# A change to a kernel

A Trainium2 kernel in raw Bass. Each change is traced through the code before it is run; then its result is given, and at the end why.

## The inputs

The reference program's inputs, by name, type and shape:

~~~text
x: float32 [3125, 64]
src: int32 [100000]
dst: int32 [100000]
edge_attr_32: float32 [100000, 32]
L0_gnn_u: float32 [64, 32]
L0_gnn_W1: float32 [160, 32]
L0_gnn_b1: float32 [32]
L0_gnn_W2: float32 [32, 32]
L0_gnn_b2: float32 [32]
L0_gnn_W3: float32 [32, 32]
L0_gnn_b3: float32 [32]
L0_gnn_W4: float32 [160, 32]
L0_gnn_b4: float32 [32]
L0_gnn_W5: float32 [32, 32]
L0_gnn_b5: float32 [32]
L0_gnn_W6: float32 [32, 64]
L0_gnn_b6: float32 [64]
L1_gnn_Wq0: float32 [64, 64]
L1_gnn_bq0: float32 [64]
L1_gnn_Wk0: float32 [64, 64]
L1_gnn_bk0: float32 [64]
L1_gnn_Wv0: float32 [64, 64]
L1_gnn_bv0: float32 [64]
L1_gnn_Ws0: float32 [64, 64]
L1_gnn_bs0: float32 [64]
L1_gnn_ln0_g: float32 [64]
L1_gnn_ln0_b: float32 [64]
L1_gnn_Wq: float32 [3, 64, 64]
L1_gnn_bq: float32 [3, 64]
L1_gnn_Wk: float32 [3, 64, 64]
L1_gnn_bk: float32 [3, 64]
L1_gnn_Wv: float32 [3, 64, 64]
L1_gnn_bv: float32 [3, 64]
L1_gnn_Ws: float32 [3, 64, 64]
L1_gnn_bs: float32 [3, 64]
L1_gnn_ln_g: float32 [3, 64]
L1_gnn_ln_b: float32 [3, 64]
L2_gnn_W1: float32 [4, 4]
L2_gnn_W2: float32 [16, 16]
L2_gnn_epsilons: float32 [4]
L2_gnn_mlp1_w: float32 [16, 128]
L2_gnn_mlp1_b: float32 [16]
L2_gnn_mlp2_w: float32 [6, 16]
L2_gnn_mlp2_b: float32 [6]
L3_gnn_attn_w: float32 [128, 1]
L3_gnn_lin_w: float32 [64, 128]
L3_gnn_lin_b: float32 [64]
~~~

## The kernel

This version passes the check below. Parts that the changes do not touch are left out, as marked.

~~~python
from contextlib import ExitStack, contextmanager
import numpy as np
import concourse.bass as bass
from concourse import mybir
from concourse.alu_op_type import AluOpType as ALU
F32 = mybir.dt.float32
I32 = mybir.dt.int32
U32 = mybir.dt.uint32
BF16 = mybir.dt.bfloat16
ACT = mybir.ActivationFunctionType
AX = mybir.AxisListType
ds = bass.ds
P = 128
N = 3125
F = 64
M = 32
# ... lines 17 to 21 left out
BLK = 512
NB = 50
QE = NB * BLK
EP = 4 * QE
T = EP // P
QT = T // 4
ST = BLK // P
PAD_NODE = N
ND5 = 5
HI = 25
XW = 126
LOW = 128
# ... lines 34 to 37 left out
PB = 8
# ... lines 39 to 46 left out
class Steps:
    def __init__(self, eng, sem, base=0):
        self.eng, self.sem, self.base, self.n = eng, sem, base, 0
    def mark(self, ins):
        ins.then_inc(self.sem, 1)
        self.n += 1
    def do(self, ins):
        self.mark(ins)
        self.eng.wait_ge(self.sem, self.base + self.n)
class Phase:
# ... lines 57 to 59 left out
    def sb(self, name, shape, dt=F32):
        return self.ctx.enter_context(self.nc.sbuf_tensor(f"{self.name}_{name}", shape, dt))
    def ps(self, name, shape, dt=F32):
        return self.ctx.enter_context(self.nc.psum_tensor(f"{self.name}_{name}", shape, dt))
    def sem(self, name):
        self.sems.append(self.nc.alloc_semaphore(f"{self.name}_{name}"))
        return self.sems[-1]
# ... lines 67 to 71 left out
        ph = Phase(nc, ctx, name)
# ... lines 73 to 75 left out
def chunked(dram, lo=0, hi=NP):
# ... lines 77 to 91 left out
def setup_phase(nc, io, dram, keep):
    with phase(nc, "su") as ph:
# ... lines 94 to 122 left out
        last_in, zeroed, got_rows, idx_ready, copied = (ph.sem(n) for n in ("last_in", "zeroed", "got_rows", "idx_ready", "copied"))
        stored, dv, po, first_ready, spread = (ph.sem(n) for n in ("stored", "dv", "po", "first_ready", "spread"))
# ... lines 125 to 214 left out
        def _(dve):
# ... lines 216 to 248 left out
            for b in range(4):
                w = min(8, NC - 8 * b)
                of = pp[:, b, 0:F * w].rearrange("p (c f) -> p c f", f=F)
# ... lines 252 to 293 left out
def message_phase(nc, io, dram, keep):
    with phase(nc, "ms") as ph:
# ... lines 296 to 303 left out
        st_src = [ph.sb(f"st_src{u}", [P, ST, 4], I32) for u in range(2)]
# ... lines 305 to 308 left out
        sums = [ph.sb(f"sums{u}", [ND5 * HI, 4 * PB, LOW]) for u in range(2)]
        fold = ph.sb("fold", [ND5 * HI, HI])
        got_s = [ph.sb(f"got_s{u}", [P, ST, 4, M]) for u in range(2)]
        first_rows = [ph.sb(f"first_rows{u}", [P, ST, 4, M]) for u in range(2)]
        of_dst = [ph.sb(f"of_dst{u}", [P, BLK]) for u in range(2)]
# ... lines 314 to 317 left out
        cont = [ph.sb(f"cont{u}", [P, BLK]) for u in range(2)]
        gate = [ph.sb(f"gate{u}", [P, BLK]) for u in range(2)]
        run_sum = [ph.sb(f"run_sum{u}", [P, BLK]) for u in range(2)]
        run_max = [ph.sb(f"run_max{u}", [P, BLK]) for u in range(2)]
        out_t = ph.sb("out_t", [P, ST, 4, 2 * M])
        p1, p23, pts, pd = (ph.ps(n, [P, BLK]) for n in ("p1", "p23", "pts", "pd"))
        pc = [ph.ps(f"pc{k}", [P, 4, LOW]) for k in range(4)]
        wz, weights, staged, generated, binned, evicted, folded = (ph.sem(n) for n in (
            "wz", "weights", "staged", "generated", "binned", "evicted", "folded"))
# ... lines 327 to 333 stand in the diff
        seq_in = [ph.sem(f"seq_in{u}") for u in range(2)]
        got = [[ph.sem(f"got{u}_{i}") for i in range(ST)] for u in range(2)]
        block = ph.block()
        attr_d = io["edge_T"]
        seq_d = io["dst_seq"]
        spread_d = dram["spread"][0:EP, :].rearrange("(q b i p) f -> q b p i f", q=4, b=NB, i=ST)
# ... lines 340 to 347 left out
        def _(sp):
# ... lines 349 to 358 left out
            def load(b, at, u):
                for q in range(4):
                    sp.dma_start(first_rows[u][:, :, q, :], spread_d[q, b]).then_inc(rows_in[u], 16)
                sp.dma_start(attr[u][:, :], attr_d[:, ds(at, BLK)]).then_inc(attr_in[u], 16)
                for q in range(4):
                    sp.dma_start(seq[u][M * q:M * q + M, :],
                                 seq_d[q:q + 1, ds(at, BLK + 1)].to_broadcast([M, BLK + 1])).then_inc(seq_in[u], 16)
            load(0, 0, 0)
            load(1, BLK, 1)
            at, done, banks, step = (sp.alloc_register(n) for n in ("edges_loaded", "blocks_done", "banks_out", "steps_out"))
# ... lines 369 to 372 left out
            with sp.Fori(0, CB // 2):
                for u in range(2):
# ... lines 375 to 382 left out
                    sp.wait_ge(masked, blocks)
                    sp.wait_ge(rows_turned, blocks)
                    load(blocks + 1, sp.snap(at), u)
                    sp.wait_ge(evicted, n_out)
                    for lo, hi in ((0, 112), (112, ND5 * HI)):
                        sp.dma_start(prefix[lo:hi, ds(first, 4 * PB), :], sums[u][lo:hi, :, :]).then_inc(sums_st[u], 16)
            for b in range(CB + 2, NB):
                sp.wait_ge(multiplied, b - 1)
                sp.wait_ge(masked, b - 1)
                sp.wait_ge(rows_turned, b - 1)
# ... lines 393 to 397 left out
        def _(pool):
# ... lines 399 to 401 left out
            def body(it):
                for u in range(2):
                    pool.reg_add(turn, turn, 1)
                    now = pool.snap(turn)
                    pool.wait_ge(wz, 1)
                    pool.wait_ge(staged, now)
                    pool.wait_ge(mm1, now)
                    for i in range(ST):
                        for q in range(4):
                            pool.indirect_dma_start(
                                got_s[u][:, i, q, :], None, dram["table_src"],
                                bass.IndirectOffsetOnAxis(st_src[u][:, i, q:q + 1].bitcast(U32), 0)).then_inc(got[u][i], 16)
# ... lines 414 to 416 left out
        def _(dve):
# ... lines 418 to 420 left out
            dve.sem_inc(evicted, 8)
            dve.wait_ge(dv, 1)
# ... lines 423 to 429 stand in the diff
            dve.memset(run_max[1][:, :], 0.0).then_inc(ds0, 1)
            dve.wait_ge(ds0, 1)
            def stage(b, u):
                dve.tensor_copy(st_src[u][:, :, :].rearrange("p i q -> p q i"),
                                keep["src"][:, :].rearrange("p (q t) -> p q t", q=4)[:, :, ds(b * ST, ST)]).then_inc(staged, 1)
# ... lines 435 to 443 left out
            def evict(b, u, k, free):
                if k == 0:
                    dve.wait_ge(sums_st[u], free)
                for h in range(2):
                    j = 2 * k + h
                    dve.wait_ge(binned, PB * b + j + 5)
                    for g in range(2):
                        at = 4 * j + 2 * g
                        dve.wait_ge(evicted, 2 * (PB * b + j) + g + 8)
                        base = sums[u][:, at - 1:at, :] if at else sums[1 - u][:, 4 * PB - 1:4 * PB, :]
                        dve.tensor_tensor(sums[u][:, at:at + 2, :], pc[j % 4][0:ND5 * HI, 2 * g:2 * g + 2, :],
# ... lines 455 to 461 stand in the diff
                dve.tensor_tensor_scan(of_dst[u][:, :], cont[u][:, :], pd[:, :], of_dst[1 - u][:, BLK - 1:BLK],
                                       ALU.mult, ALU.add).then_inc(spread, 1)
                dve.wait_ge(spread, b + 1)
            def add(b, u):
                dve.wait_ge(spread, b + 1)
                dve.wait_ge(mm1, b + 3)
                dve.tensor_tensor(hin[:, :], p1[:, :], of_dst[u][:, :], ALU.add).then_inc(added, 1)
            def scans(b, u):
                dve.wait_ge(act3, b + 1)
                dve.tensor_tensor_scan(run_sum[u][:, :], cont[u][:, :], h3[:, :], run_sum[1 - u][:, BLK - 1:BLK],
                                       ALU.mult, ALU.add)
                dve.tensor_tensor_scan(run_max[u][:, :], gate[u][:, :], h3[:, :], run_max[1 - u][:, BLK - 1:BLK],
                                       ALU.add, ALU.max).then_inc(scanned, 1)
                dve.wait_ge(scanned, b + 1)
# ... lines 476 to 501 left out
            s.do(dve.tensor_reduce(fold[:, :], keep["ident"][0:ND5 * HI, 0:ND5 * HI].rearrange("p (d h) -> p h d", h=HI), AX.X, ALU.add))
# ... lines 503 to 505 left out
        def _(pe):
            pe.sem_inc(mm1, 2)
            pe.wait_ge(weights, 16 * 24)
            def turn_rows(b, u, it):
                pe.wait_ge(rows_in[u], it * 64 + 64)
                for i in range(ST):
                    ins = pe.transpose(pd[:, P * i:P * i + P], first_rows[u][:, i, :, :].rearrange("p q m -> p (q m)"),
                                       keep["ident"][:, :])
                ins.then_inc(rows_turned, 1)
# ... lines 515 to 525 left out
            pe.sem_inc(binned, 4)
            turn_rows(0, 0, 0)
            def body(it, counting, last):
                for u in range(2):
# ... lines 530 to 532 left out
                    if not (last and u == 1):
                        pe.wait_ge(spread, b + 1)
# ... lines 535 to 539 left out
                    for i in range(ST):
                        pe.wait_ge(got[u][i], it * 64 + 64)
# ... lines 542 to 553 left out
                    pe.wait_ge(scanned, b + 1)
# ... lines 555 to 557 left out
                    ins.then_inc(turned, 1)
            loop(pe, body)
            pe.wait_ge(dv, 3)
            pe.wait_ge(act1, NB)
            pe.matmul(p1[:, 0:HI], sums[1][:, 4 * PB - 1, :], fold[:, :], start=True, stop=True).then_inc(folded, 1)
        @block.scalar
        def _(act):
            act.wait_ge(weights, 16 * 24)
            act.sem_inc(turned_out, 1)
            def body(it):
# ... lines 568 to 574 stand in the diff
                    act.wait_ge(mm2, b + 1)
                    act.activation(h2[:, :], p23[:, :], ACT.Relu, bias=b2[:, 0:1]).then_inc(act2, 1)
                    act.wait_ge(mm3, b + 1)
                    act.activation(h3[:, :], p23[:, :], ACT.Identity, bias=b3[:, 0:1]).then_inc(act3, 1)
                    act.wait_ge(turned, b + 1)
                    for of, lo in ((pts, 0), (p23, M)):
                        ins = act.activation(out_t[:, :, :, lo:lo + M],
                                             of[:, :].rearrange("p (i q m) -> p i q m", i=ST, q=4), ACT.Copy)
                    ins.then_inc(turned_out, 1)
                    act.wait_ge(turned_out, b + 2)
                    for q in range(4):
                        act.dma_start(quarter[q, b], out_t[:, :, q, :]).then_inc(out_st, 16)
# ... lines 587 to 594 stand in the diff
    w = {k: ph.sb(f"ln_{k}", [P, NC]) for k in ("mean", "var", "dev", "rstd")}
    w["mid"] = ph.sb("ln_mid", [P, NC, F]) if mid is None else mid
    w["square"] = ph.sb("ln_square", [P, NC, F]) if square is None else square
    w["has_var"], w["has_dev"] = ph.sem("ln_has_var"), ph.sem("ln_has_dev")
# ... lines 599 to 612 left out
def node_phase(nc, io, dram, keep):
    with phase(nc, "nd") as ph:
# ... lines 615 to 631 left out
        loaded, got, joined, turned, copied, mm, acted, dv, rows_in = (ph.sem(n) for n in (
# ... lines 633 to 636 left out
        def _(sp):
            for q, e in enumerate(ends):
                sp.dma_start(edge_rows[:, q, :], dram["runs"][e:e + 1, :].to_broadcast([P, 2 * M])).then_inc(rows_in, 16)
# ... lines 640 to 649 left out
        def _(pool):
            for c in range(NC):
                pool.indirect_dma_start(runs[:, c, :], None, dram["runs"],
                                        bass.IndirectOffsetOnAxis(keep["last_idx"][:, c:c + 1].bitcast(U32), 0)).then_inc(got, 16)
# ... lines 654 to 725 left out
class Softmax:
    def __init__(self, nc, ph, dram, l, ring, buffers, unroll, ahead, counts=False):
        self.l, self.ring, self.buffers, self.unroll, self.ahead, self.counts = l, ring, buffers, unroll, ahead, counts
# ... lines 729 to 734 left out
        self.sums = ph.sb("sums", [P, NP])
# ... lines 736 to 753 left out
    def loop(self, eng, body):
# ... lines 755 to 758 left out
        turns = (NC - self.ahead) // self.unroll
# ... lines 760 to 766 left out
    def load(self, sp):
# ... lines 768 to 780 left out
        def again(k):
            sp.reg_add(used, used, NS)
            sp.reg_add(done, done, 1)
            n_used, n_done = sp.snap(used), sp.snap(done)
# ... lines 785 to 854 left out
    def scalar_even(self, act, c, g):
        act.wait_ge(self.turned_es, c * NG + g + 1)
        to, of = self.group(g)
# ... lines 858 to 896 left out
    def vector_odd(self, dve, c, g):
        dve.wait_ge(self.turned_es, c * NG + g + 1)
        to, of = self.group(g)
# ... lines 900 to 912 left out
def conv_phase(nc, io, dram, keep, l):
    with phase(nc, f"c{l}") as ph:
# ... lines 915 to 922 left out
        sm.dv = ph.sem("peak_steps")
        v, pa, flat = sm.v, sm.pa, sm.flat
        hT = sm.esT[:, :, :].rearrange("p k n -> p (k n)")
        (blank, loaded, turned, copied, mm, acted, staged, scored, dv) = (ph.sem(n) for n in (
            "blank", "loaded", "turned", "copied", "mm", "acted", "staged", "scored", "dv"))
# ... lines 928 to 1048 left out
            def body(c, i):
                def peak(b):
                    if sm.has(c + 2):
                        sm.vector_peak(dve, c + 2, i + 2, b, of_pair, scored)
                def logs(hf):
                    if l == 0 and sm.has(c + 3):
                        sm.vector_logs(dve, c + 3, hf)
                sm.vector_odd(dve, c, 1)
                peak(0)
                sm.vector_odd(dve, c, 3)
                peak(1)
                logs(0)
                sm.vector_odd(dve, c, 5)
                peak(2)
                peak(3)
                if sm.has(c + 2):
                    sm.vector_neg(dve, c + 2, i + 2)
                logs(1)
                sm.vector_out(dve, c, i)
                if l == 0 and sm.has(c + 4):
                    sm.vector_counts(dve, c + 4)
# ... lines 1070 to 1088 left out
        def _(act):
            act.wait_ge(mm, 1)
            act.activation(qT[:, :], flat[:, 0:NP], ACT.Copy, scale=float(F) ** -0.5).then_inc(acted, 1)
            act.wait_ge(mm, 2)
            act.activation(kT[:, :], flat[:, 0:NP], ACT.Copy).then_inc(acted, 1)
            act.wait_ge(acted, 1)
            def stage(c, i):
                act.activation(q_st[i % 3][:, :], qT[:, ds(c * P, P)], ACT.Copy).then_inc(staged, 1)
# ... lines 1097 to 1103 left out
            def body(c, i):
                sm.scalar_even(act, c, 0)
                if l == 0 and sm.has(c + 3):
                    sm.scalar_logs(act, c + 3)
                sm.scalar_even(act, c, 2)
                if sm.has(c + 3):
                    act.wait_ge(scored, (c + 1) * NS)
                    stage(c + 3, i + 3)
                if sm.has(c + 1):
                    sm.scalar_exp(act, c + 1, i + 1, 0)
                sm.scalar_even(act, c, 4)
                sm.scalar_even(act, c, 6)
                if sm.has(c + 1):
                    sm.scalar_exp(act, c + 1, i + 1, 1)
# ... lines 1118 to 1122 left out
H16 = F // D4
WS = 2 * H16 + F
SB = 8
# ... lines 1126 to 1131 stand in the diff
        xT, yT, zT = (ph.sb(n, [F, NP]) for n in ("xT", "yT", "zT"))
        w1c = ph.sb("w1c", [F, D4])
        same = ph.sb("same", [F, H16])
        w1x, w2x = ph.sb("w1x", [F, D4, H16]), ph.sb("w2x", [F, F])
        mix = ph.sb("mix", [F, 2 * H16 + F])
# ... lines 1137 to 1139 left out
        zero, loaded, turned, copied, mm, rooted, dv, stored, spread = (ph.sem(n) for n in (
# ... lines 1141 to 1144 left out
        def _(sp):
            for d in range(D4):
                sp.dma_start(w1c[H16 * d:H16 * d + H16, :], io["L2_gnn_W1"][d:d + 1, :].to_broadcast([H16, D4])).then_inc(loaded, 16)
            sp.dma_start(mix[:, 0:H16], io["mlp1_T"][0:F, :]).then_inc(loaded, 16)
            sp.dma_start(mix[:, H16:2 * H16], io["mlp1_T"][F:2 * F, :]).then_inc(loaded, 16)
            sp.wait_ge(zero, 1)
            for d in range(D4):
                lo = H16 * d
                sp.dma_start(w2x[lo:lo + H16, lo:lo + H16], io["L2_gnn_W2"]).then_inc(loaded, 16)
            sp.wait_ge(copied, 4)
            sp.dma_start(chunked(dram["sheaf_src"]), src_tab[:, :, :]).then_inc(stored, 16)
            sp.dma_start(chunked(dram["table_dst"]), dst_tab[:, :, :]).then_inc(stored, 16)
            sp.wait_ge(stored, 32)
        @block.gpsimd
        def _(pool):
            pool.wait_ge(copied, 4)
            spread_to_edges(pool, dram, keep, dst_tab, heads, stored, spread)
        @block.tensor
        def _(pe):
            for c in range(NC):
                ins = pe.transpose(pt[0:F, P * c:P * c + P], keep["x"][:, c, :], keep["ident"][:, :])
            ins.then_inc(turned, 1)
            pe.wait_ge(loaded, 16 * 10)
            pe.wait_ge(dv, 2)
            for n, (weight, of) in enumerate(((w1x[:, :, :].rearrange("p k f -> p (k f)"), xT), (w2x[:, :], yT))):
                pe.wait_ge(copied, n + 1)
# ... lines 1171 to 1174 left out
            pe.wait_ge(copied, 3)
# ... lines 1176 to 1182 left out
        def _(dve):
            dve.memset(w2x[:, :], 0.0).then_inc(zero, 1)
            s = Steps(dve, dv)
            dve.tensor_copy(mix[:, 2 * H16:2 * H16 + F], keep["ident"][0:F, 0:F])
            s.do(dve.tensor_reduce(same[:, :], keep["ident"][0:F, 0:F].rearrange("p (d f) -> p f d", d=D4), AX.X, ALU.add))
# ... lines 1188 to 1190 left out
            dve.wait_ge(turned, 1)
            dve.tensor_copy(xT[:, :], pt[0:F, 0:NP]).then_inc(copied, 1)
            for n, to in enumerate((yT, zT)):
                dve.wait_ge(mm, n + 1)
                dve.tensor_copy(to[:, :], pt[0:F, 0:NP]).then_inc(copied, 1)
# ... lines 1196 to 1199 left out
            dve.tensor_copy(src_tab[:, :, 0:2 * H16], out[:, :, 0:2 * H16])
            dve.tensor_tensor(src_tab[:, :, 2 * H16:WS], out[:, :, 2 * H16:WS], keep["dis"][:, :].rearrange("p (c o) -> p c o", o=1).to_broadcast([P, NC, F]), ALU.mult)
            dve.tensor_copy(dst_tab[:, :, 0:H16], out[:, :, H16:2 * H16])
# ... lines 1203 to 1211 stand in the diff
        bias1 = ph.sb("bias1", [P, 1])
        bias2 = ph.sb("bias2", [P, 6])
        w2 = ph.sb("w2", [P, 48])
        zin = ph.sb("zin", [P, TB, M])
# ... lines 1216 to 1228 left out
        msg = ph.sb("msg", [P, TB, F])
# ... lines 1230 to 1233 left out
        pd = ph.ps("pd", [P, SBLK])
        pp = ph.ps("pp", [P, 512])
# ... lines 1236 to 1245 stand in the diff
        sums_d = dram["sums"].rearrange("(q b i p) f -> q b p i f", q=4, b=HB, i=SB)
        spread_d = dram["spread"][0:EP, :].rearrange("(q b i p) f -> q b p i f", q=4, b=HB, i=SB)
# ... lines 1248 to 1259 stand in the diff
        def _(sp):
            for k in range(8):
                sp.dma_start(bias1[H16 * k:H16 * k + H16, :], column(io["L2_gnn_mlp1_b"])).then_inc(loaded, 16)
            sp.dma_start(bias2[:, :], row(io["mlp2_b"]).to_broadcast([P, 6])).then_inc(loaded, 16)
            sp.wait_ge(zero, 1)
            for k in range(8):
# ... lines 1266 to 1275 stand in the diff
            sp.reg_mov(at, SBLK)
            sp.reg_mov(done, 0)
            sp.reg_mov(masks, 0)
# ... lines 1279 to 1289 stand in the diff
                again(1)
                again(0)
            again(1)
        @block.gpsimd
# ... lines 1294 to 1300 stand in the diff
                pool.wait_ge(staged, now)
                pool.wait_ge(messaged, now)
# ... lines 1303 to 1310 stand in the diff
            dve.memset(w2[:, :], 0.0).then_inc(zero, 1)
            dve.memset(got_s[0][:, :, :], 0.0)
            dve.memset(zin[:, :, :], 0.0)
# ... lines 1314 to 1323 left out
            dve.tensor_copy(brow[:, :].rearrange("p (m k) -> p m k", k=6),
                            bias2[0:1, :].rearrange("p (o k) -> p o k", o=1).to_broadcast([1, SB * 8, 6]))
# ... lines 1326 to 1342 stand in the diff
                flat_dots, flat_rn = (t[:, :, :, :].rearrange("p m k u -> p (m k) u") for t in (dots, rn))
                def each_row(t):
                    return t[:, :, :].rearrange("p m k -> p (m k)").rearrange("p (n o) -> p n o", o=1).to_broadcast([P, 2 * MT, 4])
                s.mark(dve.tensor_tensor(cross[:, :, :], low[:, :, 0:6:5], low[:, :, 3:4].to_broadcast([P, MT, 2]), ALU.mult))
# ... lines 1347 to 1363 left out
                dve.sem_inc(sized, 1)
# ... lines 1365 to 1369 left out
                dve.sem_inc(used, 1)
                both = q[:, :, :, :, :].rearrange("p (t v) k u r -> p t v (k u r)", v=2)
                ORDER = (0, 1, 3, 2)
                for a in range(4):
                    at = 4 * ORDER[a]
# ... lines 1375 to 1381 left out
                m4 = msg[:, :, :].rearrange("p t (a h) -> p t a h", a=4)
                t4 = term[:, :, :].rearrange("p t (a h) -> p t a h", a=4)
                for k in range(4):
# ... lines 1385 to 1391 stand in the diff
                dve.sem_inc(messaged, 1)
            stage(0, 1)
            stage(1, 0)
            s = Steps(dve, dv)
# ... lines 1396 to 1424 stand in the diff
                ins.then_inc(rows_turned, 1)
            def hidden_and_entries(n, u):
                loops = is_block(n, 0)
                if not loops:
                    pe.wait_ge(spread, n)
                    for h in range(2):
                        pe.matmul(pz[:, 4 * h:4 * h + 4, :].rearrange("p i n -> p (i n)"), keep["ident"][:, :],
                                  of_dst[u][:, 512 * h:512 * h + 512], start=True, stop=False)
                    pe.wait_ge(zined, n)
                for i in range(SB):
                    ins = pe.matmul(pz[:, i, :], zin[:, 4 * i:4 * i + 4, :].rearrange("p t f -> p (t f)"), keep["ident"][:, :],
                                    start=loops, stop=loops or i % 4 == 3)
                ins.then_inc(zed, 1)
                pe.wait_ge(hidden, n + 1)
                if not loops:
                    pe.wait_ge(filled, n * 5)
                pe.matmul(pp[:, 0:SB * 48], ones[:, :], brow[:, :], start=True, stop=False)
                for i in range(SB):
# ... lines 1443 to 1465 stand in the diff
                        to_scan(j + 2)
                    pe.wait_ge(copied, n * 4 + j - 3)
# ... lines 1468 to 1483 stand in the diff
            def entries_out(n):
                act.wait_ge(parred, n + 1)
                if not is_block(n, 0):
                    act.wait_ge(used, n)
                act.activation(low[:, :, :], entries, ACT.Copy).then_inc(filled, 1)
                act.activation(basis[:, :, 0, 0, 1:4], entries[:, :, 0:3], ACT.Copy).then_inc(filled, 1)
                act.activation(basis[:, :, 0, 1, 2:4], entries[:, :, 3:5], ACT.Copy).then_inc(filled, 1)
                act.activation(basis[:, :, 1, 1, 1], entries[:, :, 3], ACT.Copy, scale=-1.0).then_inc(filled, 1)
                act.activation(basis[:, :, 1, 0, 2], entries[:, :, 5], ACT.Copy, scale=-1.0).then_inc(filled, 1)
            hide(0)
# ... lines 1494 to 1508 stand in the diff
                    act.wait_ge(backed, n * 4 + j - 3)
                    act.activation(out_t[:, 4 * h:4 * h + 4, 2 * k:2 * k + 2, :],
                                   pout[:, :].rearrange("p (i k f) -> p i k f", i=4, k=2), ACT.Copy).then_inc(copied, 1)
# ... lines 1512 to 1518 stand in the diff
        agg = ph.sb("agg", [P, NC, F])
        edge_rows = ph.sb("edge_rows", [P, 3, F])
# ... lines 1521 to 1524 left out
        loaded, got, dv, lowered, grew, tanhed = (ph.sem(n) for n in ("loaded", "got", "dv", "lowered", "grew", "tanhed"))
# ... lines 1526 to 1528 left out
        def _(sp):
            for q, e in enumerate(ends):
                sp.dma_start(edge_rows[:, q, :], dram["sums"][e:e + 1, :].to_broadcast([P, F])).then_inc(loaded, 16)
            sp.dma_start(coeff[:, :], row(io["L2_gnn_epsilons"]).to_broadcast([P, D4])).then_inc(loaded, 16)
        @block.gpsimd
        def _(pool):
            for c in range(NC):
                pool.indirect_dma_start(agg[:, c, :], None, dram["sums"],
                                        bass.IndirectOffsetOnAxis(keep["last_idx"][:, c:c + 1].bitcast(U32), 0)).then_inc(got, 16)
        @block.vector
        def _(dve):
# ... lines 1540 to 1545 left out
            dve.wait_ge(got, 16 * NC)
# ... lines 1547 to 1572 left out
def attention_phase(nc, io, dram, keep, out):
    with phase(nc, "at") as ph:
# ... lines 1575 to 1585 left out
        sm.dv = ph.sem("peak_steps")
        v, pa, flat = sm.v, sm.pa, sm.flat
        (loaded, turned, copied, mm, low_made, relued, scored, dv, joined, back, normed, done) = (ph.sem(n) for n in (
            "loaded", "turned", "copied", "mm", "low_made", "relued", "scored", "dv", "joined", "back", "normed", "done"))
# ... lines 1590 to 1618 left out
            def body(c, i):
                for g in (0, 1, 2):
                    sm.turn(pe, keep["ident"][:, :], c, i, g)
                for g in (3, 4, 5, 6):
                    sm.apply(pe, c, i, g - 3)
                    sm.turn(pe, keep["ident"][:, :], c, i, g)
                for g in (4, 5, 6):
                    sm.apply(pe, c, i, g)
# ... lines 1627 to 1637 left out
        def _(dve):
# ... lines 1639 to 1663 left out
            def body(c, i):
                more = sm.has(c + 2)
                for b in range(NS):
                    if more:
                        prepare(c + 2, i + 2, b)
                    if b < 3:
                        sm.vector_odd(dve, c, 2 * b + 1)
                    if more and b:
                        peak(c + 2, i + 2, b - 1)
                if more:
                    peak(c + 2, i + 2, NS - 1)
                    sm.vector_neg(dve, c + 2, i + 2)
                sm.vector_out(dve, c, i)
# ... lines 1677 to 1680 left out
            dve.sem_inc(joined, 1)
            dve.wait_ge(back, 1)
            dve.tensor_copy(catT[:, :], flat[:, 0:NP]).then_inc(copied, 1)
# ... lines 1684 to 1689 left out
            dve.sem_inc(normed, 1)
        @block.scalar
        def _(act):
            act.wait_ge(mm, 1)
            act.wait_ge(copied, 2)
            act.activation(src_low[:, :], flat[:, 0:N], ACT.Copy, scale=SLOPE).then_inc(low_made, 1)
            def relu(c, i, h):
                lo, hi = HALVES[h]
                act.activation(sm.xs[i % 4][:, lo:hi], src_all[:, lo:hi], ACT.Relu,
                               bias=col[:, ds(c, 1)] if type(c) is not int else col[:, c:c + 1]).then_inc(relued, 1)
# ... lines 1700 to 1704 left out
            def body(c, i):
                sm.scalar_even(act, c, 0)
                sm.scalar_even(act, c, 2)
                if sm.has(c + 1):
                    sm.scalar_exp(act, c + 1, i + 1, 0)
                sm.scalar_even(act, c, 4)
                if sm.has(c + 3):
                    relu(c + 3, i + 3, 0)
                sm.scalar_even(act, c, 6)
                if sm.has(c + 1):
                    sm.scalar_exp(act, c + 1, i + 1, 1)
                if sm.has(c + 3):
                    relu(c + 3, i + 3, 1)
            sm.loop(act, body)
            norm_scalar(act, w, 1)
def program(nc, io, out):
    def scratch(name, shape, dt=F32):
        return nc.dram_tensor(name, shape, dt, kind="Internal").ap()
    dram = {
        "table_src": scratch("table_src", (NP, M)), "table_dst": scratch("table_dst", (NP, M)),
        "prefix": scratch("prefix", ((IT + 1) * ND5, NP)), "runs": scratch("runs", (EP, 2 * M)),
        "src_tiles": scratch("src_tiles", (T, P), I32),
# ... lines 1727 to 1733 stand in the diff
            return ctx.enter_context(nc.sbuf_tensor(name, shape, dt))
        keep = {n: sb(n, [P, NC]) for n in ("nid", "first", "last", "degree", "out_deg")}
        keep.update({n: sb(n, [P, T], I32) for n in ("src", "dst")})
        keep["last_idx"], keep["first_idx"] = sb("last_idx", [P, NC], I32), sb("first_idx", [P, NC], I32)
        keep["head_idx"] = sb("head_idx", [P, 1], I32)
        keep["ident"] = sb("ident", [P, P])
# ... lines 1740 to 1759 left out
def kernel(**inputs):
# ... lines 1761 to 1767 left out
    of = np.full(EP, PAD_NODE, src.dtype)
# ... lines 1769 to 1789 left out
    io = {k: nc.dram_tensor(f"in_{k}", v.shape, mybir.dt.from_np(v.dtype), kind="ExternalInput").ap()
          for k, v in arrays.items()}
# ... lines 1792 to 1795 left out
~~~

## The check

Each version is built for the chip and then run in the instruction-level simulator with its race detector on. The run must end, and the outputs must be finite and agree with the reference within bounds. A version can fail by a data race, a semaphore race, a deadlock, NaN or inf, wrong values, a read of memory that it has not written, or a refusal by the build. The simulator fills memory that was never written with NaN and refuses most reads of bytes that still belong to an earlier tile.

## Change 1, to the kernel above

~~~diff
--- before.py
+++ after.py
@@ -327,7 +327,6 @@
         multiplied, mm1, mm2, mm3, act1, act2, act3 = (ph.sem(n) for n in ("multiplied", "mm1", "mm2", "mm3", "act1", "act2", "act3"))
         scanned, turned, masked, turned_out, out_st = (ph.sem(n) for n in ("scanned", "turned", "masked", "turned_out", "out_st"))
         dv, ds0, rows_turned, spread, added = (ph.sem(n) for n in ("dv", "ds0", "rows_turned", "spread", "added"))
-        cont_st = [ph.sem(f"cont_st{u}") for u in range(2)]
         sums_st = [ph.sem(f"sums_st{u}") for u in range(2)]
         rows_in = [ph.sem(f"rows_in{u}") for u in range(2)]
         attr_in = [ph.sem(f"attr_in{u}") for u in range(2)]
@@ -423,7 +422,6 @@
             dve.tensor_copy(iota[:, :], numbers[:, :]).then_inc(dv, 1)
             for u in range(2):
                 dve.sem_inc(sums_st[u], 32)
-                dve.sem_inc(cont_st[u], 16)
             dve.memset(sums[1][:, :, :], 0.0)
             dve.memset(run_sum[1][:, :], 0.0)
             dve.memset(of_dst[1][:, :], 0.0)
@@ -455,7 +453,6 @@
                                           base.to_broadcast([ND5 * HI, 2, LOW]), ALU.add).then_inc(evicted, 1)
             def along(b, u, it):
                 dve.wait_ge(seq_in[u], it * 64 + 64)
-                dve.wait_ge(cont_st[u], it * 16 + 16)
                 dve.tensor_tensor(cont[u][:, :], seq[u][:, 1:BLK + 1], seq[u][:, 0:BLK], ALU.is_equal).then_inc(masked, 1)
                 dve.wait_ge(masked, b + 1)
                 dve.wait_ge(rows_turned, b + 1)
@@ -568,7 +565,6 @@
                 for u in range(2):
                     b = it * 2 + u
                     act.wait_ge(masked, b + 1)
-                    act.dma_start(dram["cont"][:, ds(b * BLK, BLK)], cont[u][0:P:M, :]).then_inc(cont_st[u], 16)
                     act.activation(gate[u][:, :], cont[u][:, :], ACT.Copy, scale=BIG, bias=-BIG)
                     act.wait_ge(added, b + 1)
                     act.activation(h1[:, :], hin[:, :], ACT.Relu, bias=b1[:, 0:1]).then_inc(act1, 1)
@@ -587,8 +583,6 @@
                     act.wait_ge(out_st, b * 64 + 64)
             with act.Fori(0, NB // 2) as it:
                 body(it)
-            for u in range(2):
-                act.wait_ge(cont_st[u], 16 + 16 * (NB // 2))
 def spread(col, f=F):
     return col.rearrange("p (c o) -> p c o", o=1).to_broadcast([P, NC, f])
 def norm_scratch(ph, mid=None, square=None):
@@ -1126,6 +1120,9 @@
 TB = 4 * SB
 HB = QT // SB
 SBLK = SB * P
+RING = 3
+TURN = 2 * RING
+assert HB % TURN == 1 and HB > TURN
 assert NC <= TB and HB % 2 == 1 and HB * SB == QT and 2 * H16 == M
 def sheaf_tables_phase(nc, io, dram, keep):
     with phase(nc, "st") as ph:
@@ -1203,9 +1200,11 @@
             dve.tensor_copy(dst_tab[:, :, H16:2 * H16], out[:, :, 0:H16]).then_inc(copied, 1)
 def sheaf_phase(nc, io, dram, keep):
     with phase(nc, "sh") as ph:
-        got_s = [ph.sb(f"got_s{u}", [P, TB, WS]) for u in range(2)]
+        got_s = [ph.sb(f"got_s{r}", [P, TB, WS]) for r in range(RING)]
         st_src = [ph.sb(f"st_src{u}", [P, SB, 4], I32) for u in range(2)]
-        cont4 = [ph.sb(f"cont4{u}", [P, SBLK]) for u in range(2)]
+        seq4 = [ph.sb(f"seq4{u}", [P, SBLK + 1], I32) for u in range(2)]
+        seq2 = [[ph.sb(f"seq2{g}_{u}", [P, SBLK + 1], I32) for u in range(2)] for g in range(2)]
+        cont4 = ph.sb("cont4", [P, SBLK])
         cont2 = [[ph.sb(f"cont2{g}_{u}", [P, SBLK]) for u in range(2)] for g in range(2)]
         first_rows = [ph.sb(f"first_rows{u}", [P, SB, 4, M]) for u in range(2)]
         of_dst = [ph.sb(f"of_dst{u}", [P, SBLK]) for u in range(2)]
@@ -1236,10 +1235,10 @@
         pin = [ph.ps(f"pin{k}", [P, 512]) for k in range(2)]
         pout = ph.ps("pout", [P, 512])
         (zero, loaded, ready, staged, messaged, zed, zined, hidden, parred, filled, used, sized, rooted, turned, scanned, backed,
-         copied, stored, rows_turned, spread, dv) = (ph.sem(n) for n in (
+         copied, stored, masked, rows_turned, spread, dv) = (ph.sem(n) for n in (
              "zero", "loaded", "ready", "staged", "messaged", "zed", "zined", "hidden", "parred", "filled", "used", "sized", "rooted",
-             "turned", "scanned", "backed", "copied", "stored", "rows_turned", "spread", "dv"))
-        got = [ph.sem(f"got{u}") for u in range(2)]
+             "turned", "scanned", "backed", "copied", "stored", "masked", "rows_turned", "spread", "dv"))
+        got = [ph.sem(f"got{r}") for r in range(RING)]
         seq_in = [ph.sem(f"seq_in{u}") for u in range(2)]
         rows_in = [ph.sem(f"rows_in{u}") for u in range(2)]
         block = ph.block()
@@ -1248,12 +1247,18 @@
         PIECES = [(k, h) for k in range(2) for h in range(2)]
         entries = pp[:, 0:SB * 48].rearrange("p (m k) -> p m k", k=6)
         def loop(eng, body):
-            body(1, 1, 0)
-            with eng.Fori(0, HB // 2 - 1) as it:
-                body(it * 2 + 2, 0, it)
-                body(it * 2 + 3, 1, it + 1)
-            body(HB - 1, 0, HB // 2 - 1)
-            body(HB, 1, HB // 2)
+            body(1, 0)
+            with eng.Fori(0, HB // TURN - 1) as it:
+                for c in range(2, TURN + 2):
+                    body(c, it)
+            for c in range(2, TURN + 2):
+                body(c, HB // TURN - 1)
+        def number(c, it):
+            return it * TURN + c
+        def side(c, it):
+            return c % 2, it * (TURN // 2) + (c - 1) // 2
+        def ring(c, it):
+            return c % RING, it * (TURN // RING) + (c - 1) // RING
         def is_block(n, *blocks):
             return type(n) is int and n in blocks
         @block.sync
@@ -1266,10 +1271,11 @@
                 sp.dma_start(w2[H16 * k:H16 * k + H16, 6 * k:6 * k + 6], io["mlp2_T"]).then_inc(loaded, 16)
             def load(b, at, u):
                 for k in range(4):
-                    of = dram["cont"][k:k + 1, ds(at, SBLK)]
+                    of = io["dst_seq"][k:k + 1, ds(at, SBLK + 1)]
                     sp.dma_start(first_rows[u][:, :, k, :], spread_d[k, b]).then_inc(rows_in[u], 16)
-                    sp.dma_start(cont4[u][M * k:M * k + M, :], of.to_broadcast([M, SBLK])).then_inc(seq_in[u], 16)
-                    sp.dma_start(cont2[k // 2][u][F * (k % 2):F * (k % 2) + F, :], of.to_broadcast([F, SBLK])).then_inc(seq_in[u], 16)
+                    sp.dma_start(seq4[u][M * k:M * k + M, :], of.to_broadcast([M, SBLK + 1])).then_inc(seq_in[u], 16)
+                    sp.dma_start(seq2[k // 2][u][F * (k % 2):F * (k % 2) + F, :],
+                                 of.to_broadcast([F, SBLK + 1])).then_inc(seq_in[u], 16)
             load(0, 0, 1)
             load(1, SBLK, 0)
             at, done, masks = (sp.alloc_register(n) for n in ("sheaf_edges_at", "sheaf_blocks_done", "sheaf_masks_done"))
@@ -1279,11 +1285,10 @@
             def again(u):
                 sp.reg_add(at, at, SBLK)
                 sp.reg_add(done, done, 1)
-                sp.reg_add(masks, masks, 4)
+                sp.reg_add(masks, masks, 3)
                 n_done, n_masks = sp.snap(done), sp.snap(masks)
                 sp.wait_ge(zero, 1)
-                sp.wait_ge(scanned, n_masks)
-                sp.wait_ge(spread, n_done)
+                sp.wait_ge(masked, n_masks)
                 sp.wait_ge(rows_turned, n_done)
                 load(n_done + 1, sp.snap(at), u)
             with sp.Fori(0, (HB - 3) // 2):
@@ -1294,7 +1299,8 @@
         def _(pool):
             turn = pool.alloc_register("sheaf_turn")
             pool.reg_mov(turn, 0)
-            def body(n, u, it):
+            def body(c, it):
+                u, r = c % 2, c % RING
                 pool.reg_add(turn, turn, 1)
                 now = pool.snap(turn)
                 pool.wait_ge(ready, 1)
@@ -1303,8 +1309,8 @@
                 for i in range(SB):
                     for k in range(4):
                         pool.indirect_dma_start(
-                            got_s[u][:, 4 * i + k, :], None, dram["sheaf_src"],
-                            bass.IndirectOffsetOnAxis(st_src[u][:, i, k:k + 1].bitcast(U32), 0)).then_inc(got[u], 16)
+                            got_s[r][:, 4 * i + k, :], None, dram["sheaf_src"],
+                            bass.IndirectOffsetOnAxis(st_src[u][:, i, k:k + 1].bitcast(U32), 0)).then_inc(got[r], 16)
             loop(pool, body)
         @block.vector
         def _(dve):
@@ -1326,17 +1332,21 @@
             dve.tensor_copy(got_s[0][:, 0:NC, :], keep["src_tab"][:, :, :])
             dve.tensor_tensor(zin[:, 0:NC, :], keep["src_tab"][:, :, 0:M], keep["dst_tab"][:, :, :], ALU.add).then_inc(ready, 1)
             dve.wait_ge(ready, 2)
-            dve.sem_inc(messaged, 1)
+            dve.sem_inc(messaged, RING - 1)
             def stage(b, u):
                 dve.tensor_copy(st_src[u][:, :, :].rearrange("p i k -> p k i"),
                                 keep["src"][:, :].rearrange("p (k t) -> p k t", k=4)[:, :, ds(b * SB, SB)]).then_inc(staged, 1)
-            def along(n, u, it):
-                dve.wait_ge(seq_in[u], it * 128 + 128)
+            def along(c, it):
+                n, (u, turns) = number(c, it), side(c, it)
+                dve.wait_ge(seq_in[u], turns * 128 + 128)
+                for to, of in ((cont4, seq4[u]), (cont2[0][u], seq2[0][u]), (cont2[1][u], seq2[1][u])):
+                    dve.tensor_tensor(to[:, :], of[:, 1:SBLK + 1], of[:, 0:SBLK], ALU.is_equal).then_inc(masked, 1)
+                dve.wait_ge(masked, n * 3)
                 dve.wait_ge(rows_turned, n)
-                dve.tensor_tensor_scan(of_dst[u][:, :], cont4[u][:, :], pd[:, :], of_dst[1 - u][:, SBLK - 1:SBLK],
+                dve.tensor_tensor_scan(of_dst[u][:, :], cont4[:, :], pd[:, :], of_dst[1 - u][:, SBLK - 1:SBLK],
                                        ALU.mult, ALU.add).then_inc(spread, 1)
                 dve.wait_ge(spread, n)
-            def messages(n, u, s, between=lambda: None):
+            def messages(n, r, s, between=lambda: None):
                 dve.wait_ge(filled, n * 5 + 5)
                 columns = basis[:, :, :, :, :].rearrange("p m k u r -> p (m k) u r")
                 done = q[:, :, :, :, :].rearrange("p m k u r -> p (m k) u r")
@@ -1385,7 +1395,7 @@
                     b = ORDER[k]
                     s.do(dve.tensor_tensor(
                         t4 if k else m4,
-                        got_s[u][:, :, 2 * H16 + H16 * b:2 * H16 + H16 * (b + 1)].rearrange("p t (o h) -> p t o h", o=1)
+                        got_s[r][:, :, 2 * H16 + H16 * b:2 * H16 + H16 * (b + 1)].rearrange("p t (o h) -> p t o h", o=1)
                         .to_broadcast([P, TB, 4, H16]), ga[:, :, :, k:k + 1].to_broadcast([P, TB, 4, H16]), ALU.mult))
                     if k:
                         s.do(dve.tensor_tensor(msg[:, :, :], msg[:, :, :], term[:, :, :], ALU.add))
@@ -1396,29 +1406,36 @@
             messages(0, 0, s)
             PER = s.n
             s.do(dve.tensor_copy(keep["loops"][:, :, :], msg[:, 0:NC, :]))
-            along(1, 1, 0)
-            def body(n, u, it):
-                dve.wait_ge(got[u], it * 512 + 512)
-                if not is_block(n, HB - 1, HB):
-                    stage(n + 1, u)
-                def between():
-                    if not is_block(n, HB):
-                        along(n + 1, 1 - u, it + (1 - u))
-                s = Steps(dve, dv, n * PER + 1)
-                messages(n, u, s, between)
-                assert s.n == PER
+            along(1, 0)
+            def scans(c, it):
+                n, u = number(c, it), c % 2
                 for j, (k, h) in enumerate(PIECES):
                     dve.wait_ge(turned, n * 4 + j - 3)
                     dve.tensor_tensor_scan(run[k][h][:, :], cont2[k][u][:, 512 * h:512 * h + 512], pin[j % 2][:, :],
                                            run[k][1 - h][:, 511:512], ALU.mult, ALU.add).then_inc(scanned, 1)
                     dve.wait_ge(scanned, n * 4 + j - 3)
+            def body(c, it):
+                n, (r, turns) = number(c, it), ring(c, it)
+                dve.wait_ge(got[r], turns * 512 + 512)
+                if not is_block(n, HB - 1, HB):
+                    stage(n + 1, c % 2)
+                def between():
+                    if not is_block(n, 1):
+                        scans(c - 1, it)
+                    if not is_block(n, HB):
+                        along(c + 1, it)
+                s = Steps(dve, dv, n * PER + 1)
+                messages(n, r, s, between)
+                assert s.n == PER
             loop(dve, body)
+            scans(TURN + 1, HB // TURN - 1)
         @block.tensor
         def _(pe):
             pe.wait_ge(loaded, 16 * 17)
             pe.wait_ge(ready, 2)
-            def turn_rows(n, u, it):
-                pe.wait_ge(rows_in[u], it * 64 + 64)
+            def turn_rows(c, it):
+                u, turns = side(c, it)
+                pe.wait_ge(rows_in[u], turns * 64 + 64)
                 for i in range(SB):
                     ins = pe.transpose(pd[:, P * i:P * i + P], first_rows[u][:, i, :, :].rearrange("p k m -> p (k m)"),
                                        keep["ident"][:, :])
@@ -1443,23 +1460,17 @@
                     ins = pe.matmul(pp[:, 48 * i:48 * i + 48], hz[:, i, :], w2[:, :], start=False, stop=(i == SB - 1))
                 ins.then_inc(parred, 1)
             hidden_and_entries(0, 0)
-            turn_rows(1, 1, 0)
+            turn_rows(1, 0)
             hidden_and_entries(1, 1)
             pe.sem_inc(copied, 1)
-            def body(n, u, it):
-                if not is_block(n, HB):
-                    turn_rows(n + 1, 1 - u, it + (1 - u))
-                    hidden_and_entries(n + 1, 1 - u)
-                pe.wait_ge(messaged, n + 2)
-                def to_scan(j):
-                    k, h = PIECES[j]
-                    for i in range(4 * h, 4 * h + 4):
-                        ins = pe.transpose(pin[j % 2][:, P * (i % 4):P * (i % 4) + P],
-                                           msg[:, 4 * i + 2 * k:4 * i + 2 * k + 2, :].rearrange("p t f -> p (t f)"),
-                                           keep["ident"][:, :])
-                    ins.then_inc(turned, 1)
-                to_scan(0)
-                to_scan(1)
+            def to_scan(j):
+                k, h = PIECES[j]
+                for i in range(4 * h, 4 * h + 4):
+                    ins = pe.transpose(pin[j % 2][:, P * (i % 4):P * (i % 4) + P],
+                                       msg[:, 4 * i + 2 * k:4 * i + 2 * k + 2, :].rearrange("p t f -> p (t f)"),
+                                       keep["ident"][:, :])
+                ins.then_inc(turned, 1)
+            def sums_back(n):
                 for j, (k, h) in enumerate(PIECES):
                     pe.wait_ge(scanned, n * 4 + j - 3)
                     if j + 2 < len(PIECES):
@@ -1468,16 +1479,29 @@
                     for i in range(4):
                         ins = pe.transpose(pout[:, P * i:P * i + P], run[k][h][:, P * i:P * i + P], keep["ident"][:, :])
                     ins.then_inc(backed, 1)
+            def body(c, it):
+                n = number(c, it)
+                if not is_block(n, HB):
+                    turn_rows(c + 1, it)
+                if not is_block(n, 1):
+                    sums_back(number(c - 1, it))
+                if not is_block(n, HB):
+                    hidden_and_entries(number(c + 1, it), (c + 1) % 2)
+                pe.wait_ge(messaged, n + RING)
+                to_scan(0)
+                to_scan(1)
             loop(pe, body)
+            sums_back(HB)
         @block.scalar
         def _(act):
             act.wait_ge(loaded, 16 * 17)
             def hide(n):
                 act.wait_ge(zed, n + 1)
                 act.activation(hz[:, :, :], pz[:, :, :], ACT.Relu, bias=bias1[:, 0:1]).then_inc(hidden, 1)
-            def sources(n, u, it):
-                act.wait_ge(got[u], it * 512 + 512)
-                act.activation(zin[:, :, :], got_s[u][:, :, 0:M], ACT.Copy).then_inc(zined, 1)
+            def sources(c, it):
+                r, turns = ring(c, it)
+                act.wait_ge(got[r], turns * 512 + 512)
+                act.activation(zin[:, :, :], got_s[r][:, :, 0:M], ACT.Copy).then_inc(zined, 1)
             def roots(n):
                 act.wait_ge(sized, n + 1)
                 act.activation(rn[:, :, :, :], inverse[:, :, :, :], ACT.Sqrt).then_inc(rooted, 1)
@@ -1494,15 +1518,10 @@
             act.wait_ge(ready, 2)
             entries_out(0)
             roots(0)
-            sources(1, 1, 0)
+            sources(1, 0)
             hide(1)
             entries_out(1)
-            def body(n, u, it):
-                roots(n)
-                if not is_block(n, HB):
-                    sources(n + 1, 1 - u, it + (1 - u))
-                    hide(n + 1)
-                    entries_out(n + 1)
+            def sums_out(n):
                 if not is_block(n, 1):
                     act.wait_ge(stored, n * 64 - 64)
                 for j, (k, h) in enumerate(PIECES):
@@ -1512,7 +1531,17 @@
                 act.wait_ge(copied, n * 4 + 1)
                 for k in range(4):
                     act.dma_start(sums_d[k, n - 1], out_t[:, :, k, :]).then_inc(stored, 16)
+            def body(c, it):
+                n = number(c, it)
+                roots(n)
+                if not is_block(n, 1):
+                    sums_out(number(c - 1, it))
+                if not is_block(n, HB):
+                    sources(c + 1, it)
+                    hide(number(c + 1, it))
+                    entries_out(number(c + 1, it))
             loop(act, body)
+            sums_out(HB)
             act.wait_ge(stored, HB * 64)
 def sheaf_node_phase(nc, io, dram, keep):
     with phase(nc, "sn") as ph:
@@ -1727,7 +1756,7 @@
         "logs": scratch("logs", (NP, N)),
         "sheaf_src": scratch("sheaf_src", (NP, WS)),
         "spread": scratch("spread", (EP + NP, M)),
-        "sums": scratch("sums", (EP, F)), "cont": scratch("cont", (4, QE)),
+        "sums": scratch("sums", (EP, F)),
     }
     with ExitStack() as ctx:
         def sb(name, shape, dt=F32):
~~~

### Trace

1. The hunks in order.
- Message phase: `cont_st`, its prime, its wait, the `dram["cont"]` store and its tail wait go.
- Constants: `RING = 3`, `TURN = 6` and an assert.
- Sheaf buffers: three `got_s`; new `seq4`, `seq2` in I32; one `cont4` in place of two.
- Semaphores: `masked` is added and `got` becomes three.
- `loop` is rewritten with `number`, `side` and `ring`.
- SP: loads come from `io["dst_seq"]`, guarded by `masked` and `rows_turned`.
- Pool: gathers go into `got_s[r]`.
- DVE: `messaged` is primed with 2, masks are computed in `along`, and `scans(c-1)` moves into `between`.
- PE: `sums_back(c-1)` is delayed by one block.
- ACT: `sources` uses the ring and `sums_out(c-1)` is delayed.
- DRAM: `cont` is dropped.

2. Message phase. Does anything still need `cont_st`? It ordered only the store's accesses: its read of `cont[u]` and, by the tail wait, its write of `dram["cont"]`. The other foreign reader is ACT's `gate[u]` activation. `scans(b, u)` waits `act3 >= b + 1`, and that increment sits later on ACT than the gate. ScalarE is strict FIFO by the Trainium skill's TensorE page, and `scans(b)` itself reads `cont[u]` and `gate[u]`, so a rewrite of `cont[u]` has to follow it on DVE. The printed reader of `dram["cont"]` was the sheaf load, now replaced. The wait, prime and store leave together.

3. Loop arithmetic. M=32 and F=64 with 2*H16 == M give H16=16, WS=96. QT=200, HB=25, SBLK=1024, and 25 % 6 = 1. Blocks run 1; then Fori of 25//6-1 = 3 trips covering 2..7, 8..13, 14..19; then it=3 covering 20..25. `side`: n=1 gives (1,0), n=2 (0,0), n=3 (1,1). For c=8, it=0 it gives (0,3), and the even blocks 2,4,6,8 take turns 0..3. `ring`: n=1 (1,0), 2 (2,0), 3 (0,0), 4 (1,1), c=8 (2,2) after 2 and 5. A trip adds 3 to side turns and 2 to ring turns. For n=25 (c=7, it=3): side (1,12), ring (1,8). All agree.

4. SP loads. Each load adds 4*2*16 = 128 to `seq_in[u]` and 64 to `rows_in[u]`, as the waits say. The first `again(1)` has done=1 and masks=3 and loads block 3 into side 1. Its last user is block 1, whose three mask instructions make `masked` 3; `first_rows[1]` was read by the transposes behind `rows_turned` 1. Dropping `scanned` and `spread` is sound, since the DMA no longer writes `cont2` or `cont4`. Count: 2+22+1 = 25 loads. The last column range starts at 24*1024 = 24576 and ends at 25601; the message phase's last range is 49*512+513 = 25601. Both fit alike.

5. Are two turns of `seq_in[u]` ever in flight together? The next turn needs `masked`, which DVE raises only after the full 128 of the earlier one. `rows_in` is the same through PE. That closes the shared-semaphore hazard in the DMA page of the Trainium skill.

6. Masks. `is_equal` of I32 slices [1:1025] and [0:1024], all in SBUF from partition 0, into F32, the form the message phase uses on `seq`. Node numbers are below 2^24, so exact. The dtype of `dst_seq` is in lines left out. Values equal what `cont` held: same rows, same positions. `wait_ge(masked, n*3)` precedes the scan. `cont4` is single: its reader, the spread scan of block n, is waited on with `spread >= n` before `along(n+1)` writes it.

7. `cont2[g][u]`. In messages(n), `between` runs scans(n-1), reading side (n-1)%2, then along(n+1), writing the same side. Is the order right? Each scan is followed by `wait_ge(scanned, ...)`, so the reads end first. Block n's mask lies in the other side until messages(n+1). Two buffers suffice.

8. Ring of `got_s`. `messaged` starts at 2 and messages(n) brings it to n+3. Pool block 3 waits 3, so messages(0), which reads `got_s[0]`, has ended. Block 4 waits 4, so messages(1) on `got_s[1]` has ended. ACT's `sources(n)` read precedes `filled` for n, which messages(n) waits on. PE's `n + RING` is exactly messages(n) done. Each gather writes 32 rows of full WS width, so slots 1 and 2 need no memset. 32*16 = 512 per turn.

9. `st_src`: body n waits gather n, then writes `st_src[n%2]` for block n+2. At 24 and 25 it is skipped; n=23 stages block 25. Closed.

10. Is `msg` overwritten while PE still transposes it? PE issues to_scan(0),(1) of n-1 after messages(n-1), and to_scan(2),(3) in sums_back(n-1), during messages(n). DVE's scans(n-1) waits `turned` up to (n-1)*4 before leaving `between`. The call site of `between` is in lines left out; the printed writes of `msg` are in the later `for k in range(4)` loop, after `sized` and `used`. Earlier `between` carried `along`, which PE needed while DVE waited for roots, so it fits between `sized` and that loop. The printed lines show no earlier write to `msg`.

11. `pin`, `run`, `pout`. to_scan(0) of n follows sums_back(n-1), which waited all four `scanned`, so `pin[0]` and `pin[1]` are free. to_scan(2) waits scan 0 while DVE scans `pin[1]`, another bank. Scan 0 of n writes `run[0][0]` after `turned` 4n-3, which follows PE's reads of `run` for n-1, and the TensorE page says matmuls complete in program order. `pout`: `copied` starts at 1; block 1, j=0 waits 1, then 2, 3, 4. ACT's final wait 4n+1 matches.

12. `pd`: turn_rows(n+1) in PE body n follows hidden_and_entries(n), which waited `spread >= n`. `pz` and `pp` keep `hidden` and `filled` waits. `zin`: sources(n+1) comes after hide(n), which waited `zed`. `of_dst[u]` of n+1 is rewritten after `filled` of n, later than PE's read for n-1.

13. Deadlock, middle n. DVE in messages(n) waits for to_scan(2),(3) of n-1. PE body n first does turn_rows(n+1), whose load needs the masks of n-1, already made. sums_back(n-1), j=0: `copied` needed is the total after sums_out(n-2), done in ACT body n-1. j=1 issues to_scan(3) before needing ACT's first copy, so the scans can end even if ACT is late. ACT does roots(n), then sums_out(n-1), then sources(n+1). PE's hidden(n+1) needs `spread` n+1, from along(n+1) right after scans. entries_out(n+1) needs `used` n+1, raised after roots. No cycle.

14. Ends. In Fori, c=2, it=0, sums_out gets an expression for 1, so it waits `stored >= 0`, satisfied. Body(1) skips the earlier block on all three engines. Afterwards scans(7, 3) is block 25, side 1; sums_back(25) and sums_out(25) follow, and `stored` ends at 1600. `Steps` base n*PER+1 still holds, since scans and masks use their own semaphores.

15. Space. Growth is 12288 + 8200 + 16400 - 4096 = 32792 bytes per partition. The full total cannot be formed because of tiles left out; the named tiles with the kept tables come to roughly 190 KB against 208 KiB. PSUM is unchanged.

16. Weighing: no count disagrees. The riskiest access is messages(n) writing `msg` while PE's delayed to_scan(3) of n-1 reads it; `dve.wait_ge(turned, n * 4 + j - 3)` inside `scans(c - 1, it)` closes it. The remaining doubts are the space total and the hidden place of `between`. The forecast is a pass.

Verdict before the run: it passes the check (chance of passing: 84 in 100).

### Result

The version passed the check.

## Why change 1 passed

A near version deadlocked:

~~~text
DeadlockException: Deadlock detected!
simulate(): machine quiescent with 22 timeline(s) still parked — deadlock:
  Core 0: DVE waits for SP, SP waits for DVE.
  The program has branches, so an instruction said to be still to come may never run.
  Core 0: DVE is stuck at I-12946 (EventSemapho
~~~

From that version to this one (the hunks that bear on the fault; 9 others are left out):

~~~diff
--- before.py
+++ after.py
@@ -1289,9 +1286,8 @@
                 sp.reg_add(at, at, SBLK)
                 sp.reg_add(done, done, 1)
-                sp.reg_add(masks, masks, 4)
+                sp.reg_add(masks, masks, 3)
                 n_done, n_masks = sp.snap(done), sp.snap(masks)
                 sp.wait_ge(zero, 1)
-                sp.wait_ge(scanned, n_masks)
-                sp.wait_ge(spread, n_done)
+                sp.wait_ge(masked, n_masks)
                 sp.wait_ge(rows_turned, n_done)
                 load(n_done + 1, sp.snap(at), u)
@@ -1344,6 +1340,9 @@
                 n, (u, turns) = number(c, it), side(c, it)
                 dve.wait_ge(seq_in[u], turns * 128 + 128)
+                for to, of in ((cont4, seq4[u]), (cont2[0][u], seq2[0][u]), (cont2[1][u], seq2[1][u])):
+                    dve.tensor_tensor(to[:, :], of[:, 1:SBLK + 1], of[:, 0:SBLK], ALU.is_equal).then_inc(masked, 1)
+                dve.wait_ge(masked, n * 3)
                 dve.wait_ge(rows_turned, n)
-                dve.tensor_tensor_scan(of_dst[u][:, :], cont4[u][:, :], pd[:, :], of_dst[1 - u][:, SBLK - 1:SBLK],
+                dve.tensor_tensor_scan(of_dst[u][:, :], cont4[:, :], pd[:, :], of_dst[1 - u][:, SBLK - 1:SBLK],
                                        ALU.mult, ALU.add).then_inc(spread, 1)
                 dve.wait_ge(spread, n)
@@ -1422,8 +1421,8 @@
                     stage(n + 1, c % 2)
                 def between():
+                    if not is_block(n, 1):
+                        scans(c - 1, it)
                     if not is_block(n, HB):
                         along(c + 1, it)
-                    if not is_block(n, 1):
-                        scans(c - 1, it)
                 s = Steps(dve, dv, n * PER + 1)
                 messages(n, r, s, between)
~~~

The sheaf loop could most easily break where the delayed scans of block n-1 meet the mask of block n+1, which uses the same side of `cont2`. Inside `between`, `scans(c - 1, it)` now precedes `along(c + 1, it)`, so `cont2[k][u]` is read, and waited for through `scanned`, before the `is_equal` writes replace it. The loads now fill `seq4` and `seq2`, so beside the one-time `zero`, SP waits only for `masked` and `rows_turned`, and for the load of block n+1 their counts do not depend on the delayed scans of block n-1.

The near version had neither. SP loaded block 3 only after `sp.wait_ge(scanned, n_masks)` with 4, the four scans of block 1. DVE, in messages of block 2, called `along` for block 3 first. That waits for `seq_in`, which only this load fills, and the scans of block 1 came after it. That is a cycle, and it fits "DVE waits for SP, SP waits for DVE". The message does not say which wait I-12946 is, so the `seq_in` wait is the likely one.

The guard edit alone opens this cycle; the order edit alone would leave a deadlock, since PE's `turn_rows` of block 3 stands before `sums_back` of block 1 and waits for the same load. The order is needed for the data: with the `masked` guard and `along` still first, the mask of block n+1 would overwrite the one that `scans` of block n-1 has yet to read (not run). The deciding rule comes from the code: a wait cannot precede, on its own queue, the work that meets it.

On a chip. No chip run of this version is shown, and a pass in the simulator leaves that open.

The trace in hindsight. The forecast was right. Steps 4, 7 and 13 decided it: the load of block 3 needs `masked` 3 from block 1, `scans(n-1)` precedes `along(n+1)`, and the wait chain closes without a cycle. The recount agrees: 25 loads, last column 25601, `stored` 1600, `messaged` n+3, growth of 32792 bytes. Step 10 guessed where `between` is called, and step 15's "roughly 190 KB" rested on left-out tiles. The pass shows that the build accepts the space and that the checker finds no race or deadlock at the real call site. It does not confirm the 190 KB figure.

To carry over. When a consumer is delayed by one block in a two-buffer pipeline, check that on its own queue it stands before the wait for a load whose guard needs that consumer, and before any rewrite of the buffer it reads.
